# A change to a kernel

A Trainium2 kernel in Tile for eight cores. Each change is traced through the code before it is run; then its result is given, and at the end why.

## The inputs

From the reference program:

~~~python
kernel_name = 'mk_seq_preln_d1_jaxref_r8_c805de'
~~~

The reference program's inputs, by name, type and shape, before any split over the cores:

~~~text
L0_attn_x: bfloat16 [8, 512, 128]
L0_attn_ln0_g: bfloat16 [128]
L0_attn_ln0_b: bfloat16 [128]
L0_attn_ln1_g: bfloat16 [128]
L0_attn_ln1_b: bfloat16 [128]
L0_attn_time_decay: bfloat16 [128]
L0_attn_time_first: bfloat16 [128]
L0_attn_tm_k: bfloat16 [128]
L0_attn_tm_v: bfloat16 [128]
L0_attn_tm_r: bfloat16 [128]
L0_attn_Wk: bfloat16 [128, 128]
L0_attn_Wv: bfloat16 [128, 128]
L0_attn_Wr: bfloat16 [128, 128]
L0_attn_Wo: bfloat16 [128, 128]
L0_attn_cm_k: bfloat16 [128]
L0_attn_cm_r: bfloat16 [128]
L0_attn_Wck: bfloat16 [128, 512]
L0_attn_Wcv: bfloat16 [512, 128]
L0_attn_Wcr: bfloat16 [128, 128]
L0_ffn_ln1_g: bfloat16 [128]
L0_ffn_ln1_b: bfloat16 [128]
L0_ffn_ln2_g: bfloat16 [128]
L0_ffn_ln2_b: bfloat16 [128]
L0_ffn_Wq: bfloat16 [128, 128]
L0_ffn_Wk: bfloat16 [128, 128]
L0_ffn_Wv: bfloat16 [128, 128]
L0_ffn_Wo: bfloat16 [128, 128]
L0_ffn_Wg: bfloat16 [128, 8]
L0_ffn_W1: bfloat16 [8, 128, 512]
L0_ffn_b1: bfloat16 [8, 512]
L0_ffn_W2: bfloat16 [8, 512, 128]
L0_ffn_b2: bfloat16 [8, 128]
~~~

## The kernel

This version passes the check below.

~~~python
import concourse.bass as bass
import concourse.tile as tile
from concourse import mybir
from concourse.masks import make_identity
from concourse.libnrt import PhysicalAddress, get_dma_mask_from_physical, logical_to_physical_core_id
F32 = mybir.dt.float32
BF = mybir.dt.bfloat16
HF = mybir.dt.float16
ACT = mybir.ActivationFunctionType
ALU = mybir.AluOpType
T, C, FF, E, H = 512, 128, 512, 8, 16
EPS = 1e-5
SHIFT = 40.0
ZLO, ZHI = 1e-25, 1e30
def input_shard_spec():
    return {"L0_attn_x": (("core_a", "core_b", "hbm"), None, None)}
def kernel(tc, ins, outs):
    nc = tc.nc
    V, S, G, P = nc.vector, nc.scalar, nc.gpsimd, nc.tensor
    A = lambda n: ins["L0_attn_" + n]
    Fn = lambda n: ins["L0_ffn_" + n]
    out = outs[0]
    with tc.sbuf_pool(name="w", bufs=1) as wp, tc.sbuf_pool(name="a", bufs=1) as ap:
        def wt(shape, dt=BF, name=None):
            return wp.tile(shape, dt, name=name)
        def at(shape, dt=BF, name=None):
            return ap.tile(shape, dt, name=name)
        xtok = at([128, 4, 128], BF, "xtok")
        names = [("a", "ln0_g"), ("a", "ln0_b"), ("a", "tm_k"), ("a", "tm_v"), ("a", "tm_r"),
                 ("a", "time_decay"), ("a", "time_first")]
        names2 = [("a", "ln1_g"), ("a", "ln1_b"), ("a", "cm_k"), ("a", "cm_r"),
                  ("f", "ln1_g"), ("f", "ln1_b"), ("f", "ln2_g"), ("f", "ln2_b")]
        NV, NV2 = len(names), len(names2)
        vrow = wt([NV, 128], BF, "vrow")
        vrow2 = wt([NV2, 128], BF, "vrow2")
        src = {sn: (A(sn[1]) if sn[0] == "a" else Fn(sn[1])) for sn in names + names2}
        nc.sync.dma_start(out=xtok[:].rearrange("p (f k) c -> p f k c", f=2), in_=A("x")[0].rearrange("(f p k) c -> p f k c", f=2, k=2))
        for i in range(NV):
            nc.sync.dma_start(out=vrow[i:i + 1, :], in_=src[names[i]][:].unsqueeze(0))
        S.preload_act_table_set("natural_log_exp_and_others")
        def load(name, src, shape, eng):
            t = wt(shape, BF, name)
            eng.dma_start(out=t[:], in_=src)
            return t
        wk = load("wk", A("Wk")[:], [128, 128], G)
        ident = wt([128, 128], BF, "ident")
        make_identity(nc, ident[:])
        wr = load("wr", A("Wr")[:], [128, 128], nc.sync)
        wv = load("wv", A("Wv")[:], [128, 128], nc.sync)
        wo = load("wo", A("Wo")[:], [128, 128], G)
        for i in range(NV2):
            (nc.sync if i % 2 else G).dma_start(out=vrow2[i:i + 1, :], in_=src[names2[i]][:].unsqueeze(0))
        wck = load("wck", A("Wck")[:], [128, 512], nc.sync)
        wcr = load("wcr", A("Wcr")[:], [128, 128], G)
        wcv = load("wcv", A("Wcv")[:].rearrange("(c p) d -> p c d", p=128), [128, 4, 128], nc.sync)
        fq = load("fq", Fn("Wq")[:], [128, 128], nc.sync)
        fk = load("fk", Fn("Wk")[:], [128, 128], nc.sync)
        fv = load("fv", Fn("Wv")[:], [128, 128], nc.sync)
        fo = load("fo", Fn("Wo")[:], [128, 128], nc.sync)
        fg = load("fg", Fn("Wg")[:], [128, 8], nc.sync)
        b2 = load("b2", Fn("b2")[:], [8, 128], nc.sync)
        b1r = load("b1r", Fn("b1")[:].rearrange("e (c p) -> (e c) p", p=128), [32, 128], nc.sync)
        w1 = load("w1", Fn("W1")[:].rearrange("e d f -> d e f"), [128, 8, 512], nc.sync)
        w2 = load("w2", Fn("W2")[:].rearrange("e (c p) d -> p e c d", p=128), [128, 8, 4, 128], nc.sync)
        identh = wt([128, 128], HF, "identh")
        cm = wt([128, 128], BF, "cm")
        jm = wt([128, 128], BF, "jm")
        G.memset(jm[:], 1.0 / 128)
        eps1 = wt([128, 1], F32, "eps1")
        V.memset(eps1[:], EPS)
        eps2 = wt([128, 1], F32, "eps2")
        V.memset(eps2[:], EPS * EPS)
        c30 = wt([128, 1], F32, "c30")
        V.memset(c30[:], 30.0)
        every = at([128, 8, 512], BF, "every")
        vec = wt([128, 8], F32, "vec")
        vec2 = wt([128, 8], F32, "vec2")
        hm = wt([128, 4], F32, "hm")
        b1t = wt([128, 32], F32, "b1t")
        ctxT = at([128, 512], HF, "ctxT")
        xmT = at([128, 512], HF, "xmT")
        qT = at([128, 512], HF, "qT")
        kf = at([128, 512], HF, "kf")
        km = at([128, 4, 512], HF, "km")
        vaug = at([128, 4, 16, 9], HF, "vaug")
        ET = mybir.EngineType
        with tc.psum_pool(name="pm", bufs=8) as pm:
            def ps(shape=(128, 512), dt=F32):
                return pm.tile(list(shape), dt, name="ps")
            man = tc.manual_schedule(engines={ET.Activation, ET.DVE, ET.Pool, ET.PE})
            man.__enter__()
            st0 = at([128, 4, 6], F32, "st0")
            mv0 = at([128, 4, 2], F32, "mv0")
            for n in range(4):
                V.bn_stats(out=st0[:, n, :], in_=xtok[:, n, :])
            for n in range(4):
                V.bn_aggr(out=mv0[:, n, :], in_=st0[:, n, :])
            lr0 = at([128, 2, 4], F32, "lr0")
            r0 = at([128, 2, 4], F32, "r0")
            S.activation(out=lr0[:, 0, :], in_=mv0[:, :, 1], func=ACT.Ln, bias=eps2[:], scale=1.0 + EPS)
            S.activation(out=lr0[:, 1, :], in_=mv0[:, :, 1], func=ACT.Ln, bias=eps1[:], scale=1.0)
            S.activation(out=r0[:], in_=lr0[:], func=ACT.Exp, scale=-0.5)
            V.tensor_copy(out=identh[:], in_=ident[:])
            col = {sn: vec[:, i:i + 1] for i, sn in enumerate(names)}
            col.update({sn: vec2[:, i:i + 1] for i, sn in enumerate(names2)})
            xbt = at([128, 4, 128], HF, "xbt")
            for n in range(4):
                V.tensor_scalar(out=xbt[:, n, :], in0=xtok[:, n, :], scalar1=mv0[:, n, 0:1],
                                scalar2=r0[:, 0, n:n + 1], op0=ALU.subtract, op1=ALU.mult)
            pv = ps((128, 8), BF)
            P.transpose(pv[:, :NV], vrow[:], ident[:NV, :NV])
            V.tensor_copy(out=vec[:, :NV], in_=pv[:, :NV])
            dw = wt([128, 1], F32, "dw")
            S.activation(out=dw[:], in_=col[("a", "time_decay")], func=ACT.Exp)
            V.tensor_scalar(out=dw[:], in0=dw[:], scalar1=-1.0, scalar2=None, op0=ALU.mult)
            def mixw(w, t, n, tag, eng, eng2=None):
                wa = wt([128, n], HF, "wa" + tag)
                wb = wt([128, n], HF, "wb" + tag)
                if eng is S:
                    S.activation(out=wa[:], in_=w[:], func=ACT.Copy, scale=t)
                else:
                    eng.tensor_scalar(out=wa[:], in0=w[:], scalar1=t, scalar2=None, op0=ALU.mult)
                (eng2 or eng).tensor_tensor(out=wb[:], in0=w[:], in1=wa[:], op=ALU.subtract)
                return wa, wb
            wka, wkb = mixw(wk, col[("a", "tm_k")], 128, "k", V)
            wra, wrb = mixw(wr, col[("a", "tm_r")], 128, "r", S, G)
            wva, wvb = mixw(wv, col[("a", "tm_v")], 128, "v", S, G)
            xlt = at([128, 4, 128], HF, "xlt")
            xa = at([128, 514], HF, "xa")
            G.memset(xa[:, 0:2], 0.0)
            for f in range(2):
                px = ps((128, 2, 128), HF)
                for k in range(2):
                    n = 2 * f + k
                    P.transpose(px[:, k, :], xbt[:, n, :], identh[:])
                V.tensor_scalar(out=xa[:, 2 + 256 * f:258 + 256 * f].rearrange("c (p k) -> c k p", k=2), in0=px[:],
                                scalar1=col[("a", "ln0_g")], scalar2=col[("a", "ln0_b")], op0=ALU.mult, op1=ALU.add)
            pv2 = ps((128, 8), BF)
            P.transpose(pv2[:], vrow2[:], ident[:NV2, :NV2])
            V.tensor_copy(out=vec2[:], in_=pv2[:])
            def hv(t, f, o=0):
                return t[:, o + 256 * f:o + 256 * f + 256]
            def mix2(wa, wb, x, f, pt):
                P.matmul(pt, lhsT=wa, rhs=hv(x, f, 2), start=True, stop=False)
                P.matmul(pt, lhsT=wb, rhs=hv(x, f, 1), start=False, stop=True)
            pp = at([128, 512], F32, "pp")
            ar = at([128, 4, 512], HF, "ar")
            gg = at([128, 512], F32, "gg")
            G.memset(ar[:, 0, 0:1], 0.0)
            G.memset(gg[:, 0:1], 0.0)
            ku = at([128, 512], F32, "ku")
            e1 = at([128, 512], F32, "e1")
            e2 = at([128, 512], HF, "e2")
            ff = at([128, 2, 512], HF, "ff")
            vb = at([128, 512], HF, "vb")
            sr = at([128, 512], F32, "sr")
            srh = at([128, 512], HF, "srh")
            ab = at([128, 2, 514], HF, "ab")
            G.memset(ab[:, :, 0:2], 0.0)
            ev = at([128, 512], HF, "ev")
            fv2 = at([128, 512], HF, "fv2")
            den = at([128, 512], HF, "den")
            ld = at([128, 512], F32, "ld")
            rd = at([128, 512], HF, "rd")
            num = at([128, 512], HF, "num")
            rwkv = at([128, 512], HF, "rwkv")
            kp, vp, rp = [None] * 2, [None] * 2, [None] * 2
            HH = range(2)
            for f in HH:
                for lst, a_, b_ in ((kp, wka, wkb), (rp, wra, wrb), (vp, wva, wvb)):
                    lst[f] = ps((128, 256))
                    mix2(a_[:], b_[:], xa, f, lst[f][:])
            FS = [slice(0, 256), slice(256, 512)]
            LO, HI = (1, 256), (256, 512)
            def d_scan(f):
                V.tensor_tensor_scan(out=hv(pp, f), data0=dw[:].broadcast_to([128, 256]), data1=kp[f][:],
                                     initial=-1e38 if f == 0 else pp[:, 255:256], op0=ALU.add, op1=ALU.max)
            def d_ar(f):
                lo, hi = LO[f], HI[f]
                V.scalar_tensor_tensor(out=ar[:, 0, lo:hi], in0=pp[:, lo - 1:hi - 1], scalar=dw[:], in1=pp[:, lo:hi],
                                       op0=ALU.add, op1=ALU.subtract)
                V.tensor_tensor(out=hv(ar[:, 1, :], f), in0=kp[f][:], in1=hv(pp, f), op=ALU.subtract)
            def a_ku(f):
                S.activation(out=hv(ku, f), in_=kp[f][:], func=ACT.Identity, bias=col[("a", "time_first")])
            def p_gg(f):
                lo, hi = LO[f], HI[f]
                G.tensor_tensor(out=gg[:, lo:hi], in0=ku[:, lo:hi], in1=pp[:, lo - 1:hi - 1], op=ALU.subtract)
            def a_sig(f):
                S.activation(out=hv(sr, f), in_=rp[f][:], func=ACT.Relu, bias=c30[:])
                S.activation(out=hv(sr, f), in_=hv(sr, f), func=ACT.Exp, scale=-1.0, bias=c30[:])
            def a_sig2(f):
                S.activation(out=hv(sr, f), in_=hv(sr, f), func=ACT.Ln, bias=1.0)
                S.activation(out=hv(srh, f), in_=hv(sr, f), func=ACT.Exp, scale=-1.0)
            def a_e(f):
                S.activation(out=hv(e1, f), in_=hv(ar[:, 0, :], f), func=ACT.Exp)
                S.activation(out=hv(e2, f), in_=hv(ar[:, 1, :], f), func=ACT.Exp)
            def a_vb(f):
                S.activation(out=hv(vb, f), in_=vp[f][:], func=ACT.Copy)
            def d_bb(f):
                V.tensor_tensor_scan(out=hv(ab[:, 1, :], f, 2), data0=hv(e1, f), data1=hv(e2, f),
                                     initial=0.0 if f == 0 else ab[:, 1, 257:258], op0=ALU.mult, op1=ALU.add)
            def d_aa(f):
                V.tensor_tensor(out=hv(ev, f), in0=hv(e2, f), in1=hv(vb, f), op=ALU.mult)
                V.tensor_tensor_scan(out=hv(ab[:, 0, :], f, 2), data0=hv(e1, f), data1=hv(ev, f),
                                     initial=0.0 if f == 0 else ab[:, 0, 257:258], op0=ALU.mult, op1=ALU.add)
            def d_g(f):
                V.tensor_scalar(out=hv(ar[:, 2, :], f), in0=hv(gg, f), scalar1=-1.0, scalar2=0.0, op0=ALU.mult, op1=ALU.min)
                V.tensor_scalar(out=hv(ar[:, 3, :], f), in0=hv(gg, f), scalar1=0.0, scalar2=None, op0=ALU.min)
            def a_ff(f):
                S.activation(out=ff[:, :, FS[f]], in_=ar[:, 2:4, FS[f]], func=ACT.Exp)
            def p_fv(f):
                G.tensor_tensor(out=hv(fv2, f), in0=ff[:, 1, FS[f]], in1=hv(vb, f), op=ALU.mult)
            def d_den(f):
                V.tensor_tensor(out=hv(den, f), in0=ff[:, 0, FS[f]], in1=hv(ab[:, 1, :], f, 1), op=ALU.mult)
                V.tensor_tensor(out=hv(den, f), in0=hv(den, f), in1=ff[:, 1, FS[f]], op=ALU.add)
            def a_rd(f):
                S.activation(out=hv(ld, f), in_=hv(den, f), func=ACT.Ln)
                S.activation(out=hv(rd, f), in_=hv(ld, f), func=ACT.Exp, scale=-1.0)
            def d_num(f):
                V.tensor_tensor(out=hv(num, f), in0=ff[:, 0, FS[f]], in1=hv(ab[:, 0, :], f, 1), op=ALU.mult)
                V.tensor_tensor(out=hv(num, f), in0=hv(num, f), in1=hv(fv2, f), op=ALU.add)
                V.tensor_tensor(out=hv(num, f), in0=hv(num, f), in1=hv(srh, f), op=ALU.mult)
            def d_out(f):
                V.tensor_tensor(out=hv(rwkv, f), in0=hv(num, f), in1=hv(rd, f), op=ALU.mult)
            def p_xlt(n):
                G.tensor_scalar(out=xlt[:, n, :], in0=xtok[:, n, :], scalar1=mv0[:, n, 0:1],
                                scalar2=r0[:, 1, n:n + 1], op0=ALU.subtract, op1=ALU.mult)
            wm = ps((128, 2, 256))
            def warm(rhs, n):
                for _ in range(n // 2):
                    P.matmul(wm[:], lhsT=identh[:], rhs=rhs.unsqueeze(1).broadcast_to([128, 2, 256]), start=True, stop=True)
                for _ in range(n % 2):
                    P.matmul(wm[:, 0, :], lhsT=identh[:], rhs=rhs, start=True, stop=True)
            wom = wt([128, 1], F32, "wom")
            V.tensor_reduce(out=wom[:], in_=wo[:], axis=mybir.AxisListType.X, op=ALU.add)
            V.tensor_scalar(out=wom[:], in0=wom[:], scalar1=-1.0 / 128, scalar2=None, op0=ALU.mult)
            woc = wt([128, 128], HF, "woc")
            V.tensor_scalar(out=woc[:], in0=wo[:], scalar1=wom[:], scalar2=None, op0=ALU.add)
            a_ku(0)
            d_scan(0)
            a_sig(0)
            a_sig2(0)
            d_ar(0)
            warm(hv(ar[:, 1, :], 0), 5)
            a_e(0)
            warm(hv(e2, 0), 5)
            p_gg(0)
            p_xlt(0)
            p_xlt(1)
            d_scan(1)
            a_vb(0)
            a_ku(1)
            d_bb(0)
            d_ar(1)
            a_e(1)
            a_sig(1)
            warm(hv(e2, 1), 6)
            p_gg(1)
            p_xlt(2)
            p_xlt(3)
            d_aa(0)
            d_g(0)
            a_ff(0)
            warm(ff[:, 0, 0:256], 6)
            a_vb(1)
            wcra, wcrb = mixw(wcr, col[("a", "cm_r")], 128, "cr", S, G)
            p_fv(0)
            wcka, wckb = mixw(wck, col[("a", "cm_k")], 512, "ck", S, G)
            d_bb(1)
            d_den(0)
            warm(hv(den, 0), 6)
            a_rd(0)
            d_aa(1)
            d_g(1)
            a_ff(1)
            a_sig2(1)
            warm(ff[:, 0, 256:512], 5)
            d_num(0)
            warm(hv(num, 0), 1)
            p_fv(1)
            sq = at([128, 512], BF, "sq")
            lv = at([128, 512], F32, "lv")
            rs = at([128, 2, 512], F32, "rs")
            xh = at([128, 512], HF, "xh")
            xcm = at([128, 514], HF, "xcm")
            G.memset(xcm[:, 0:2], 0.0)
            s2 = at([128, 512], F32, "s2")
            sg = at([128, 512], HF, "sg")
            kk = at([128, 4, 512], HF, "kk")
            rk = at([128, 512], F32, "rk")
            hT = at([128, 512], HF, "hT")
            G.memset(vaug[:], 1.0)
            def rstd(var, f, i, scale, epst):
                S.activation(out=hv(lv, f), in_=var[:], func=ACT.Ln, bias=epst[:], scale=scale)
                S.activation(out=hv(rs[:, i, :], f), in_=hv(lv, f), func=ACT.Exp, scale=-0.5)
            tv = lambda t, k: t[:].rearrange("c (p k) -> c k p", k=2)[:, k, :]
            x1c, xx1, var1, kv = ([None] * 2 for _ in range(4))
            def lb1(f):
                x1c[f] = ps((128, 256))
                P.matmul(x1c[f][:], lhsT=woc[:], rhs=hv(rwkv, f), start=True, stop=False)
                for k in range(2):
                    P.matmul(tv(x1c[f], k), lhsT=xlt[:, 2 * f + k, :], rhs=identh[:], start=False, stop=(k == 1))
            def lb2a(f):
                S.activation(out=hv(sq, f), in_=x1c[f][:], func=ACT.Square)
            def lb2b(f):
                var1[f] = ps((128, 256))
                P.matmul(var1[f][:], lhsT=jm[:], rhs=hv(sq, f), start=True, stop=True)
            def lb3(f):
                V.tensor_tensor(out=hv(xh, f), in0=x1c[f][:], in1=hv(rs[:, 0, :], f), op=ALU.mult)
                V.tensor_scalar(out=hv(xcm, f, 2), in0=hv(xh, f), scalar1=col[("a", "ln1_g")],
                                scalar2=col[("a", "ln1_b")], op0=ALU.mult, op1=ALU.add)
            d_out(0)
            lb1(0)
            lb2a(0)
            warm(hv(num, 0), 4)
            lb2b(0)
            d_den(1)
            warm(hv(den, 1), 6)
            S.activation(out=hv(ld, 1), in_=hv(den, 1), func=ACT.Ln)
            S.activation(out=hv(lv, 0), in_=var1[0][:], func=ACT.Ln, bias=eps1[:], scale=1.0)
            S.activation(out=hv(rd, 1), in_=hv(ld, 1), func=ACT.Exp, scale=-1.0)
            S.activation(out=hv(rs[:, 0, :], 0), in_=hv(lv, 0), func=ACT.Exp, scale=-0.5)
            d_num(1)
            warm(hv(num, 1), 1)
            V.tensor_reduce(out=hm[:], in_=ident[:].rearrange("p (g j d) -> p j g d", g=4, j=4),
                            axis=mybir.AxisListType.XY, op=ALU.add)
            d_out(1)
            lb3(0)
            V.tensor_tensor(out=cm[:], in0=ident[:], in1=jm[:], op=ALU.subtract)
            lb1(1)
            man.__exit__(None, None, None)
            man = tc.manual_schedule(engines={ET.Activation, ET.DVE, ET.PE})
            man.__enter__()
            def xx(f):
                xx1[f] = ps((128, 256))
                P.matmul(xx1[f][:], lhsT=wo[:], rhs=hv(rwkv, f), start=True, stop=False)
                for k in range(2):
                    P.matmul(tv(xx1[f], k), lhsT=xlt[:, 2 * f + k, :], rhs=identh[:], start=False, stop=False)
                    P.matmul(tv(xx1[f], k), lhsT=xtok[:, 2 * f + k, :], rhs=ident[:], start=False, stop=(k == 1))
            pb = ps((128, 32), BF)
            P.transpose(pb[:], b1r[:], ident[:32, :32])
            rrp, kc = [None] * 2, {}
            def rr(f):
                rrp[f] = ps((128, 256))
                mix2(wcra[:], wcrb[:], xcm, f, rrp[f][:])
                kv[f] = ps((128, 256))
            def sgm(f):
                s2f = hv(s2, f)
                S.activation(out=s2f, in_=rrp[f][:], func=ACT.Relu, bias=c30[:])
                yield
                S.activation(out=s2f, in_=s2f, func=ACT.Exp, scale=-1.0, bias=c30[:])
                yield
                S.activation(out=s2f, in_=s2f, func=ACT.Ln, bias=1.0)
                yield
                S.activation(out=hv(sg, f), in_=s2f, func=ACT.Exp, scale=-1.0)
                yield
            def kcm(f, c):
                kc[f, c] = ps((128, 256))
                mix2(wcka[:, c * 128:(c + 1) * 128], wckb[:, c * 128:(c + 1) * 128], xcm, f, kc[f, c][:])
            def rl(f, c, sq_=True):
                kkv = hv(kk[:, c, :], f)
                if c in (0, 3):
                    V.tensor_scalar(out=kkv, in0=kc.pop((f, c))[:], scalar1=0.0, scalar2=None, op0=ALU.max)
                else:
                    S.activation(out=kkv, in_=kc.pop((f, c))[:], func=ACT.Relu)
                if sq_:
                    sqr(f, c)
            def sqr(f, c):
                kkv = hv(kk[:, c, :], f)
                V.tensor_tensor(out=kkv, in0=kkv, in1=kkv, op=ALU.mult)
            def kvm(f, c):
                P.matmul(kv[f][:], lhsT=wcv[:, c, :], rhs=hv(kk[:, c, :], f), start=(c == 0), stop=(c == 3))
            def c0a(f):
                V.tensor_tensor(out=hv(rk, f), in0=kv[f][:], in1=hv(sg, f), op=ALU.mult)
            def c0(f):
                V.tensor_tensor(out=hv(xmT, f), in0=hv(rk, f), in1=xx1[f][:], op=ALU.add)
            def c1(f, ps):
                xc2 = ps((128, 256))
                P.matmul(xc2[:], lhsT=cm[:], rhs=hv(xmT, f), start=True, stop=True)
                yield
                S.activation(out=hv(sq, f), in_=xc2[:], func=ACT.Square)
                var = ps((128, 256))
                P.matmul(var[:], lhsT=jm[:], rhs=hv(sq, f), start=True, stop=True)
                yield
                rstd(var, f, 0, 1.0 + EPS, eps2)
                V.tensor_tensor(out=hv(xh, f), in0=xc2[:], in1=hv(rs[:, 0, :], f), op=ALU.mult)
                V.tensor_scalar(out=hv(hT, f), in0=hv(xh, f), scalar1=col[("f", "ln1_g")],
                                scalar2=col[("f", "ln1_b")], op0=ALU.mult, op1=ALU.add)
                yield
            rr(0)
            kcm(0, 0)
            lb2a(1)
            kcm(0, 1)
            g0, g1, q0 = sgm(0), sgm(1), c1(0, ps)
            next(g0)
            lb2b(1)
            rl(0, 0)
            kcm(0, 2)
            kcm(0, 3)
            rl(0, 1)
            rstd(var1[1], 1, 0, 1.0, eps1)
            kvm(0, 0)
            lb3(1)
            next(g0)
            rl(0, 2)
            kvm(0, 1)
            rl(0, 3)
            next(g0)
            xx(0)
            rr(1)
            kcm(1, 0)
            kcm(1, 1)
            kvm(0, 2)
            next(g0)
            kvm(0, 3)
            next(g1)
            rl(1, 0, False)
            kcm(1, 2)
            kcm(1, 3)
            rl(1, 1, False)
            c0a(0)
            sqr(1, 0)
            c0(0)
            sqr(1, 1)
            next(g1)
            next(q0)
            rl(1, 2)
            kvm(1, 0)
            kvm(1, 1)
            next(q0)
            next(g1)
            rl(1, 3)
            kvm(1, 2)
            xx(1)
            kvm(1, 3)
            next(g1)
            c0a(1)
            c0(1)
            next(q0)
            V.tensor_copy(out=b1t[:], in_=pb[:])
            man.__exit__(None, None, None)
        zz = wt([1, 512], BF, "zz")
        G.memset(zz[:], 0.0)
        ones = wt([128, 1], BF, "ones")
        G.memset(ones[:], 1.0)
        I32 = mybir.dt.int32
        def tk(t, f, k):
            return t[:, 256 * f:256 * f + 256].rearrange("c (p k) -> c k p", k=2)[:, k, :]
        rz = at([128, 4, 16], F32, "rz")
        ctok = at([128, 4, 128], HF, "ctok")
        st2 = at([128, 4, 6], F32, "st2")
        mv2 = at([128, 4, 2], F32, "mv2")
        r2 = at([128, 4, 1], F32, "r2")
        ve = at([128, 4, 1], F32, "ve")
        mh = wt([128, 4, 1], F32, "mh")
        G.memset(mh[:], -0.5)
        xh2 = at([128, 4, 128], HF, "xh2")
        mT = at([128, 512], HF, "mT")
        top = at([128, 4, 8], F32, "top")
        ts = at([128, 4], F32, "ts")
        lgs = at([128, 4, 8], F32, "lgs")
        dl = at([128, 4, 8], F32, "dl")
        mk = at([128, 4, 8], F32, "mk")
        gate = at([128, 4, 8], F32, "gate")
        gateb = at([128, 4, 8], HF, "gateb")
        gT = at([8, 4, 128], HF, "gT")
        acc = at([128, 4, 128], F32, "acc")
        yo = at([128, 512], BF, "yo")
        ok = at([128, 2, 32], F32, "ok")
        okc = at([128, 1], F32, "okc")
        okb = at([128, 1], BF, "okb")
        rzi = at([128, 2, 32], F32, "rzi")
        flag = at([1, 1], mybir.dt.int32, "flag")
        hm16 = wt([128, 16], F32, "hm16")
        st1 = at([128, 4, 6], F32, "st1")
        mv1 = at([128, 4, 2], F32, "mv1")
        r1 = at([128, 4, 1], F32, "r1")
        ve1 = at([128, 4, 1], F32, "ve1")
        xl2t = at([128, 4, 128], HF, "xl2t")
        manual = {ET.Activation, ET.PE, ET.DVE, ET.Pool}
        with tc.psum_pool(name="psc", bufs=2) as psc, tc.sbuf_pool(name="et", bufs=6) as ep, \
                tc.sbuf_pool(name="hh", bufs=20) as hp:
            man = tc.manual_schedule(engines=manual)
            man.__enter__()
            def att_s(f, j, gp, kp_):
                sp = psc.tile([128, 2, 512], F32, name="sc")
                for gi in range(2):
                    g = 2 * gp + gi
                    for i in range(2):
                        kt = 2 * kp_ + i
                        P.matmul(sp[:, gi, 256 * i:256 * i + 256],
                                 lhsT=km[32 * g:32 * g + 32, j, kt * 128:(kt + 1) * 128],
                                 rhs=qT[32 * g:32 * g + 32, 256 * f:256 * f + 256], start=True, stop=True,
                                 tile_position=(32 * g, 0))
                et = ep.tile([128, 2, 512], BF, name="et")
                S.activation(out=et[:], in_=sp[:], func=ACT.Exp, scale=8.0 ** -0.5, bias=-SHIFT)
                return et
            def att_v(et, f, j, gp, kp_):
                for gi in range(2):
                    h = 4 * (2 * gp + gi) + j
                    for i in range(2):
                        ev_ = et[:, gi, 256 * i:256 * i + 256].rearrange("p (q k) -> p k q", k=2)
                        kt = 2 * kp_ + i
                        for k in range(2):
                            P.matmul(ctx[f][:, k, h, :], lhsT=ev_[:, k, :], rhs=vaug[:, kt, h, :],
                                     start=False, stop=(kt == 3), skip_group_check=True)
            def post(f, cx, tanh):
                ns = slice(2 * f, 2 * f + 2)
                x2 = ph((128, 2, 128))
                P.matmul(x2[:], lhsT=identh[:], rhs=xl2t[:, ns, :], start=True, stop=False, skip_group_check=True)
                V.reciprocal(out=rz[:, ns, :], in_=cx[:, :, :, 8])
                V.tensor_tensor(out=ctok[:, ns, :].rearrange("p a (h d) -> p (a h) d", d=8),
                                in0=cx[:, :, :, 0:8].rearrange("p a h d -> p (a h) d"),
                                in1=rz[:, ns, :].rearrange("p a h -> p (a h)").unsqueeze(2).broadcast_to([128, 32, 8]),
                                op=ALU.mult)
                V.tensor_copy(out=rzi[:, f, :].rearrange("p (a h) -> p a h", a=2), in_=cx[:, :, :, 8])
                yield
                pct = ph((128, 256), HF)
                for k in range(2):
                    P.transpose(pct[:, k * 128:(k + 1) * 128], ctok[:, 2 * f + k, :], identh[:])
                V.tensor_copy(out=ctxT[:, 256 * f:256 * f + 256], in_=pct[:])
                yield
                for k in range(2):
                    P.matmul(x2[:, k, :], lhsT=ctxT[:, 256 * f + 128 * k:256 * f + 128 * k + 128], rhs=fo[:],
                             start=False, stop=True, skip_group_check=True)
                for k in range(2):
                    V.bn_stats(out=st2[:, 2 * f + k, :], in_=x2[:, k, :])
                for k in range(2):
                    V.bn_aggr(out=mv2[:, 2 * f + k, :], in_=st2[:, 2 * f + k, :])
                V.tensor_scalar(out=ve[:, ns, :], in0=mv2[:, ns, 1:2], scalar1=EPS, scalar2=None, op0=ALU.add)
                G.tensor_tensor(out=r2[:, ns, :], in0=ve[:, ns, :], in1=mh[:, ns, :], op=ALU.pow)
                yield
                for k in range(2):
                    n = 2 * f + k
                    V.tensor_scalar(out=xh2[:, n, :], in0=x2[:, k, :], scalar1=mv2[:, n, 0:1], scalar2=r2[:, n, :],
                                    op0=ALU.subtract, op1=ALU.mult)
                yield
                pm2 = ph((128, 2, 128), HF)
                for k in range(2):
                    n = 2 * f + k
                    P.transpose(pm2[:, k, :], xh2[:, n, :], identh[:])
                V.tensor_scalar(out=mT[:, 256 * f:256 * f + 256], in0=pm2[:].rearrange("c k p -> c (k p)"),
                                scalar1=col[("f", "ln2_g")], scalar2=col[("f", "ln2_b")], op0=ALU.mult, op1=ALU.add)
                yield
                lg = ph((128, 2, 8))
                for k in range(2):
                    n = 2 * f + k
                    P.matmul(lg[:, k, :], lhsT=mT[:, n * 128:n * 128 + 128], rhs=fg[:], start=True, stop=True)
                V.tensor_copy(out=lgs[:, ns, :], in_=lg[:])
                for k in range(2):
                    V.max(out=top[:, 2 * f + k, :], in_=lgs[:, 2 * f + k, :])
                V.tensor_tensor(out=ts[:, ns], in0=top[:, ns, 0], in1=top[:, ns, 1], op=ALU.add)
                V.scalar_tensor_tensor(out=dl[:, ns, :], in0=lgs[:, ns, :], scalar=-2.0,
                                       in1=ts[:, ns].unsqueeze(2).broadcast_to([128, 2, 8]), op0=ALU.mult, op1=ALU.add)
                V.tensor_tensor(out=mk[:, ns, :], in0=lgs[:, ns, :],
                                in1=top[:, ns, 1].unsqueeze(2).broadcast_to([128, 2, 8]), op=ALU.is_ge)
                yield
                if tanh:
                    S.activation(out=dl[:, ns, :], in_=dl[:, ns, :], func=ACT.Tanh, scale=-0.5)
                    V.tensor_scalar(out=dl[:, ns, :], in0=dl[:, ns, :], scalar1=0.5, scalar2=0.5, op0=ALU.mult, op1=ALU.add)
                else:
                    V.tensor_scalar(out=dl[:, ns, :], in0=dl[:, ns, :], scalar1=30.0, scalar2=None, op0=ALU.min)
                    S.activation(out=dl[:, ns, :], in_=dl[:, ns, :], func=ACT.Exp)
                    V.tensor_scalar(out=dl[:, ns, :], in0=dl[:, ns, :], scalar1=1.0, scalar2=None, op0=ALU.add)
                    V.reciprocal(out=dl[:, ns, :], in_=dl[:, ns, :])
                V.tensor_tensor(out=gate[:, ns, :], in0=dl[:, ns, :], in1=mk[:, ns, :], op=ALU.mult)
                V.tensor_copy(out=gateb[:, ns, :], in_=gate[:, ns, :])
                yield
                pg = ph((8, 2, 128), HF)
                for k in range(2):
                    P.transpose(pg[:, k, :], gateb[:, 2 * f + k, :], identh[:])
                V.tensor_copy(out=gT[:, ns, :], in_=pg[:])
                yield
                pr = ph((128, 2, 128))
                for k in range(2):
                    P.matmul(pr[:, k, :], lhsT=identh[:], rhs=xl2t[:, 2 * f + k, :], start=True, stop=False)
                    P.matmul(pr[:, k, :], lhsT=ctxT[:, 256 * f + 128 * k:256 * f + 128 * k + 128], rhs=fo[:],
                             start=False, stop=False)
                    P.matmul(pr[:, k, :], lhsT=tk(xmT, f, k), rhs=identh[:], start=False, stop=False)
                    P.matmul(pr[:, k, :], lhsT=gT[:, 2 * f + k, :], rhs=b2[:], start=False, stop=True)
                V.tensor_copy(out=acc[:, ns, :], in_=pr[:])
            def okz():
                for f in range(2):
                    zv = rzi[:, f, :]
                    V.tensor_scalar(out=ok[:, f, :], in0=zv, scalar1=ZLO, scalar2=None, op0=ALU.is_ge)
                    V.scalar_tensor_tensor(out=ok[:, f, :], in0=zv, scalar=ZHI, in1=ok[:, f, :],
                                           op0=ALU.is_le, op1=ALU.mult)
                V.tensor_reduce(out=okc[:], in_=ok[:].rearrange("p f z -> p (f z)"), axis=mybir.AxisListType.X, op=ALU.add)
                V.tensor_copy(out=okb[:], in_=okc[:])
            def okm(ph):
                pf = ph((128, 32))
                P.matmul(pf[0:1, 0:1], lhsT=okb[:], rhs=ones[:], start=True, stop=True)
                V.tensor_copy(out=flag[:], in_=pf[0:1, 0:1])
            def fallback(ph, pcx, psc, post, held):
                V.tensor_reduce(out=hm16[:], in_=ident[:].rearrange("p (h d) -> p h d", d=8), axis=mybir.AxisListType.X,
                                op=ALU.add)
                ctxF = at([128, 4, 16, 9], F32, "ctxF")
                qm = at([128, 512], HF, "qm")
                nm = at([128, 4], F32, "nm")
                ee = at([128, 512], HF, "ee")
                eT = at([128, 4, 128], HF, "eT")
                with tc.For_i(0, 16, 1) as h:
                    V.tensor_scalar(out=qm[:], in0=qT[:], scalar1=hm16[:, bass.ds(h, 1)], scalar2=None, op0=ALU.mult)
                    for n in range(4):
                        s_ = psc.tile([128, 2, 512], F32, name="sc")
                        P.matmul(s_[:, 0, :], lhsT=tk(qm, n // 2, n % 2), rhs=kf[:], start=True, stop=True)
                        V.tensor_reduce(out=nm[:, n:n + 1], in_=s_[:, 0, :], axis=mybir.AxisListType.X, op=ALU.max)
                        V.tensor_scalar(out=nm[:, n:n + 1], in0=nm[:, n:n + 1], scalar1=-(8.0 ** -0.5), scalar2=None,
                                        op0=ALU.mult)
                        S.activation(out=ee[:], in_=s_[:, 0, :], func=ACT.Exp, scale=8.0 ** -0.5, bias=nm[:, n:n + 1])
                        pT = ph((128, 4, 128), HF)
                        for kt in range(4):
                            P.transpose(pT[:, kt, :], ee[:, kt * 128:kt * 128 + 128], identh[:])
                        V.tensor_copy(out=eT[:], in_=pT[:])
                        cx = pcx.tile([128, 512], F32, name="ctx")
                        for kt in range(4):
                            P.matmul(cx[:, 0:9], lhsT=eT[:, kt, :],
                                     rhs=vaug[:, kt, bass.ds(h, 1), :].rearrange("p a d -> p (a d)"),
                                     start=(kt == 0), stop=(kt == 3))
                        V.tensor_copy(out=ctxF[:, n, bass.ds(h, 1), :].rearrange("p a d -> p (a d)"), in_=cx[:, 0:9])
                for _ in post(0, ctxF[:, 0:2], False):
                    pass
                for _ in post(1, ctxF[:, 2:4], True):
                    pass
                hF = at([128, 4, 512], BF, "hF")
                gF = at([128, 4, 8], F32, "gF")
                V.tensor_copy(out=gF[:], in_=gate[:])
                V.memset(gF[:, 2:4, 6:8], 0.0)
                with tc.For_i(0, 8, 1) as e:
                    for c in range(4):
                        s_ = psc.tile([128, 2, 512], F32, name="sc")
                        P.matmul(s_[:, 0, :], lhsT=w1[:, bass.ds(e, 1), c * 128:(c + 1) * 128].rearrange("p a c -> p (a c)"),
                                 rhs=mT[:], start=True, stop=True)
                        S.activation(out=hF[:, c, :], in_=s_[:, 0, :], func=ACT.Gelu_apprx_tanh,
                                     bias=b1t[:, bass.ds(e * 4 + c, 1)])
                    for m in range(4):
                        cx = pcx.tile([128, 512], F32, name="ctx")
                        for c in range(4):
                            P.matmul(cx[:, 0:128], lhsT=hF[:, c, m * 128:m * 128 + 128],
                                     rhs=w2[:, bass.ds(e, 1), c, :].rearrange("p a d -> p (a d)"),
                                     start=(c == 0), stop=(c == 3))
                        V.scalar_tensor_tensor(out=acc[:, m, :], in0=cx[:, 0:128], scalar=gF[:, m, bass.ds(e, 1)],
                                               in1=acc[:, m, :], op0=ALU.mult, op1=ALU.add)
                V.tensor_copy(out=yo[:, 0:256], in_=acc[:, 0:2, :].rearrange("p n c -> p (n c)"))
                for e, hs in held:
                    for c in range(4):
                        s_ = psc.tile([128, 2, 512], F32, name="sc")
                        P.matmul(s_[:, 0, 0:256], lhsT=w1[:, e, c * 128:(c + 1) * 128], rhs=mT[:, 256:512],
                                 start=True, stop=True)
                        S.activation(out=hs[c][:, 0:256], in_=s_[:, 0, 0:256], func=ACT.Gelu_apprx_tanh,
                                     bias=b1t[:, e * 4 + c:e * 4 + c + 1])
            def resid(f):
                ns = slice(2 * f, 2 * f + 2)
                pt = ph((128, 2, 128))
                for k in range(2):
                    P.matmul(pt[:, k, :], lhsT=tk(xmT, f, k), rhs=identh[:], start=True, stop=True)
                for k in range(2):
                    V.bn_stats(out=st1[:, 2 * f + k, :], in_=pt[:, k, :])
                for k in range(2):
                    V.bn_aggr(out=mv1[:, 2 * f + k, :], in_=st1[:, 2 * f + k, :])
                V.tensor_scalar(out=ve1[:, ns, :], in0=mv1[:, ns, 1:2], scalar1=EPS, scalar2=None, op0=ALU.add)
                G.tensor_tensor(out=r1[:, ns, :], in0=ve1[:, ns, :], in1=mh[:, ns, :], op=ALU.pow)
                for k in range(2):
                    n = 2 * f + k
                    V.tensor_scalar(out=xl2t[:, n, :], in0=pt[:, k, :], scalar1=mv1[:, n, 0:1], scalar2=r1[:, n, :],
                                    op0=ALU.subtract, op1=ALU.mult)
            def c2(f, ps):
                kp2, qp = ps((128, 256)), ps((128, 256))
                P.matmul(kp2[:], lhsT=fk[:], rhs=hv(hT, f), start=True, stop=True)
                P.matmul(qp[:], lhsT=fq[:], rhs=hv(hT, f), start=True, stop=True)
                S.activation(out=hv(kf, f), in_=kp2[:], func=ACT.Copy)
                V.tensor_copy(out=hv(qT, f), in_=qp[:])
                for j in range(4):
                    V.tensor_scalar(out=hv(km[:, j, :], f), in0=hv(kf, f), scalar1=hm[:, j:j + 1], scalar2=None,
                                    op0=ALU.mult)
            def c3(f, ps):
                vp2 = ps((128, 2, 128))
                for k in range(2):
                    n = 2 * f + k
                    P.matmul(vp2[:, k, :], lhsT=hT[:, n * 128:(n + 1) * 128], rhs=fv[:], start=True, stop=True)
                V.tensor_copy(out=vaug[:, 2 * f:2 * f + 2, :, 0:8], in_=vp2[:].rearrange("p n (h d) -> p n h d", d=8))
            heads = [(j, gp) for j in range(4) for gp in range(2)]
            steps = ([(0, j, gp, kq) for kq in range(2) for j, gp in heads] +
                     [(1, j, gp, kq) for j, gp in heads for kq in range(2)])
            ets = {}
            with tc.psum_pool(name="pm2", bufs=4) as pm2_:
                def ps2(shape, dt=F32):
                    return pm2_.tile(list(shape), dt, name="ps2")
                qt = psc.tile([128, 2, 512], F32, name="sc")
                qts = [qt[:, 0, 0:256], qt[:, 1, 0:256]]
                q1 = c1(1, lambda shape: qts.pop(0))
                next(q1)
                c2(0, ps2)
                next(q1)
                next(q1)
                ets[0] = att_s(*steps[0])
                ets[1] = att_s(*steps[1])
                c3(0, ps2)
                c2(1, ps2)
                ets[2] = att_s(*steps[2])
                ets[3] = att_s(*steps[3])
            with tc.psum_pool(name="pcx", bufs=2) as pcx, tc.psum_pool(name="pps", bufs=2) as pps:
                def ph(shape, dt=F32):
                    return pps.tile(list(shape), dt, name="ph")
                ctx = []
                for f in range(2):
                    c = pcx.tile([128, 512], F32, name="ctx")
                    P.matmul(c[:, 0:288], lhsT=zz[:, 0:128], rhs=zz[:, 0:288], start=True, stop=False, skip_group_check=True)
                    ctx.append(c[:, 0:288].rearrange("p (a h d) -> p a h d", a=2, h=16))
                p0 = None
                for i, st_ in enumerate(steps):
                    if i >= 4:
                        ets[i] = att_s(*st_)
                    if i == 4:
                        for z in (0, 1, 2):
                            att_v(ets.pop(z), *steps[z])
                    if i >= 5:
                        att_v(ets.pop(i - 2), *steps[i - 2])
                    if i == 4:
                        c3(1, ph)
                    if i == 6:
                        resid(0)
                    if i == 9:
                        resid(1)
                    if i == 10:
                        pw = ph((128, 512))
                        def warm2(n):
                            for _ in range(n):
                                P.matmul(pw[:], lhsT=identh[:], rhs=qT[:], start=True, stop=True)
                    if i == 17:
                        p0 = post(0, ctx[0], False)
                        next(p0)
                    if i in (19, 21, 23, 24, 25, 27, 29):
                        next(p0, None)
                def w1_pair(e, c0, lo, w, hts, alt=False, dry=0):
                    if alt:
                        h1 = pcx.tile([128, 512], F32, name="ctx")[:].rearrange("p (a b) -> p a b", a=2)
                    else:
                        h1 = psc.tile([128, 2, 512], F32, name="sc")
                    for _ in range(dry):
                        P.matmul(h1[:, 0, 0:w], lhsT=identh[:], rhs=qT[:, 0:w], start=True, stop=True)
                    for c in (c0, c0 + 1):
                        P.matmul(h1[:, c - c0, 0:w], lhsT=w1[:, e, c * 128:(c + 1) * 128], rhs=mT[:, lo:lo + w],
                                 start=True, stop=True)
                    for c in (c0, c0 + 1):
                        ht = hp.tile([128, 512], BF, name="ht")
                        S.activation(out=ht[:, 0:w], in_=h1[:, c - c0, 0:w], func=ACT.Gelu_apprx_tanh,
                                     bias=b1t[:, e * 4 + c:e * 4 + c + 1])
                        hts.append(ht)
                def w2_jobs(e, fs, hts, last):
                    jobs = []
                    for f in fs:
                        def job(split=False, f=f):
                            yp = pcx.tile([128, 512], F32, name="ctx")[:, 0:256].rearrange("p (n c) -> p n c", n=2)
                            o = 256 * (f - fs[0])
                            for n in range(2):
                                for c in range(4):
                                    P.matmul(yp[:, n, :], lhsT=hts[c][:, o + n * 128:o + n * 128 + 128],
                                             rhs=w2[:, e, c, :], start=(c == 0), stop=(c == 3))
                            def fin():
                                for n in range(2):
                                    m = 2 * f + n
                                    dst = yo[:, m * 128:(m + 1) * 128] if f in last else acc[:, m, :]
                                    V.scalar_tensor_tensor(out=dst, in0=yp[:, n, :], scalar=gate[:, m, e:e + 1],
                                                           in1=acc[:, m, :], op0=ALU.mult, op1=ALU.add)
                            if split:
                                return fin
                            fin()
                        jobs.append(job)
                    return jobs
                p1 = post(1, ctx[1], True)
                h5, h6, h7, h0 = [], [], [], []
                h1_ = []
                att_v(ets.pop(30), *steps[30])
                w1_pair(5, 0, 0, 256, h5)
                att_v(ets.pop(31), *steps[31])
                next(p1)
                w1_pair(5, 2, 0, 256, h5)
                w1_pair(6, 0, 0, 256, h6, True)
                next(p1)
                next(p1)
                w1_pair(6, 2, 0, 256, h6)
                next(p0, None)
                w1_pair(7, 0, 0, 256, h7)
                fin5 = w2_jobs(5, [0], h5, [])[0](True)
                next(p1)
                w1_pair(7, 2, 0, 256, h7, False, 3)
                next(p1)
                fin5()
                w1_pair(0, 0, 0, 512, h0, False, 2)
                next(p1)
                w2_jobs(6, [0], h6, [])[0]()
                next(p1)
                w1_pair(0, 2, 0, 512, h0)
                w1_pair(1, 0, 0, 512, h1_)
                w2_jobs(7, [0], h7, [])[0]()
                next(p1)
                w1_pair(1, 2, 0, 512, h1_)
                next(p1, None)
                jobs = w2_jobs(0, [0, 1], h0, [])
                jobs.pop(0)()
                jobs += w2_jobs(1, [0, 1], h1_, [])
                seq = [(e, [0, 1], [0] if e == 4 else []) for e in range(2, 5)] + [(e, [1], []) for e in (5, 6, 7)]
                held = []
                for e, fs, last in seq:
                    hts = []
                    for c in (0, 2):
                        w1_pair(e, c, 256 * fs[0], 256 * len(fs), hts)
                        for jb in jobs[:1 if len(jobs) < 4 else 2]:
                            jb()
                        jobs = jobs[1 if len(jobs) < 4 else 2:]
                    if e == 2:
                        okz()
                    if e == 3:
                        okm(ph)
                    if len(fs) == 1:
                        while len(jobs) > 1:
                            jobs.pop(0)()
                    if e > 5 and len(fs) == 1:
                        held.append((e, hts))
                    else:
                        jobs += w2_jobs(e, fs, hts, last)
                for jb in jobs:
                    jb()
                rv = nc.values_load(flag[0:1, 0:1], min_val=0, max_val=8192)
                man.__exit__(None, None, None)
                with tc.If(rv < 8192):
                    fallback(ph, pcx, psc, post, held)
                with tc.manual_schedule(engines=manual):
                    for e, hts in held:
                        w2_jobs(e, [1], hts, [1] if e == 7 else [])[0]()
        with tc.collective(replica_groups=[list(range(8))], shared_outs=[every[:]], sems=2) as cc:
            for f in range(2):
                fs = slice(256 * f, 256 * f + 256)
                ov = out[:].rearrange("r (f p k) c -> f p r (k c)", f=2, k=2)[f]
                for arm in tc.SwitchCoreId([mybir.EngineType.Pool, mybir.EngineType.SP]):
                    rank = arm.logical % 8
                    base = arm.logical - rank
                    phys = [logical_to_physical_core_id(base + r, arm.node_id_4) for r in range(8)]
                    if rank:
                        pa = PhysicalAddress.from_phys(phys[0], node_id=arm.node_id_4)
                        cc.remote_dma(every[:, rank, fs], yo[:, fs], remote_sem=cc.sems[f], pid=pa.pnc,
                                      routing_id=pa.rid,
                                      dma_engine_mask=get_dma_mask_from_physical(phys[rank], phys[0]))
                    else:
                        if f == 0:
                            cc.wait_entry_barrier(synchronizes=[every[:]])
                        n = sum(bin(get_dma_mask_from_physical(p, phys[0])).count("1") for p in phys[1:])
                        cc.wait_inc(cc.sems[f], n, acquire=[every[:, :, fs]])
                        nc.sync.dma_start(out=ov[:, 0, :], in_=yo[:, fs])
                        nc.sync.dma_start(out=ov[:, 1:8, :], in_=every[:, 1:8, fs])
~~~

## The check

Each version is built for the chip and then run in the instruction-level simulator with its race detector on. The run must end, and the outputs must be finite and agree with the reference within bounds. A version can fail by a data race, a semaphore race, a deadlock, NaN or inf, wrong values, a read of memory that it has not written, or a refusal by the build. The simulator fills memory that was never written with NaN and refuses most reads of bytes that still belong to an earlier tile. Tile gives a tile its slot at its first write; tiles of one tag take their slots in the order in which the code first writes them, while other ready work may be reordered; a deadlock over slots is found when the kernel is built. The race detector takes semaphore waits and drains, with what follows from them, as order. Queue order serves between TensorE's matmuls and transposes, except in the row-tile case below; on another engine it does not order a compute instruction's write after an earlier compute instruction's read, whatever the distance. It also counts as data races, when nothing orders them, two engines on one PSUM bank and 32-partition quadrant, reads included; two matmuls from different row tiles of one tiling mode into one bank and quadrant; and two Pool instructions in which different Q7 cores both read or both write the same 16 partitions, the cores being counted from each operand's start partition. A wait on an engine's compute instruction covers its earlier compute instructions. Most reads of SBUF or PSUM bytes last written under another tensor's name are refused, padding included.

## Change 1, to the kernel above

~~~diff
--- before.py
+++ after.py
@@ -11,7 +11,7 @@
 T, C, FF, E, H = 512, 128, 512, 8, 16
 EPS = 1e-5
 SHIFT = 40.0
-ZLO, ZHI = 1e-25, 1e30
+ZLO, ZHI = 1e20, 1e30
 def input_shard_spec():
     return {"L0_attn_x": (("core_a", "core_b", "hbm"), None, None)}
 def kernel(tc, ins, outs):
@@ -591,7 +591,7 @@
                 pf = ph((128, 32))
                 P.matmul(pf[0:1, 0:1], lhsT=okb[:], rhs=ones[:], start=True, stop=True)
                 V.tensor_copy(out=flag[:], in_=pf[0:1, 0:1])
-            def fallback(ph, pcx, psc, post, held):
+            def fallback(ph, psc, post, held, mm6):
                 V.tensor_reduce(out=hm16[:], in_=ident[:].rearrange("p (h d) -> p h d", d=8), axis=mybir.AxisListType.X,
                                 op=ALU.add)
                 ctxF = at([128, 4, 16, 9], F32, "ctxF")
@@ -612,7 +612,7 @@
                         for kt in range(4):
                             P.transpose(pT[:, kt, :], ee[:, kt * 128:kt * 128 + 128], identh[:])
                         V.tensor_copy(out=eT[:], in_=pT[:])
-                        cx = pcx.tile([128, 512], F32, name="ctx")
+                        cx = s_[:, 1, :]
                         for kt in range(4):
                             P.matmul(cx[:, 0:9], lhsT=eT[:, kt, :],
                                      rhs=vaug[:, kt, bass.ds(h, 1), :].rearrange("p a d -> p (a d)"),
@@ -634,7 +634,7 @@
                         S.activation(out=hF[:, c, :], in_=s_[:, 0, :], func=ACT.Gelu_apprx_tanh,
                                      bias=b1t[:, bass.ds(e * 4 + c, 1)])
                     for m in range(4):
-                        cx = pcx.tile([128, 512], F32, name="ctx")
+                        cx = psc.tile([128, 2, 512], F32, name="sc")[:, 1, :]
                         for c in range(4):
                             P.matmul(cx[:, 0:128], lhsT=hF[:, c, m * 128:m * 128 + 128],
                                      rhs=w2[:, bass.ds(e, 1), c, :].rearrange("p a d -> p (a d)"),
@@ -649,6 +649,7 @@
                                  start=True, stop=True)
                         S.activation(out=hs[c][:, 0:256], in_=s_[:, 0, 0:256], func=ACT.Gelu_apprx_tanh,
                                      bias=b1t[:, e * 4 + c:e * 4 + c + 1])
+                mm6()
             def resid(f):
                 ns = slice(2 * f, 2 * f + 2)
                 pt = ph((128, 2, 128))
@@ -822,13 +823,22 @@
                         jobs += w2_jobs(e, fs, hts, last)
                 for jb in jobs:
                     jb()
+                yp6 = pcx.tile([128, 512], F32, name="ctx")
+                def mm6():
+                    for n in range(2):
+                        for c in range(4):
+                            P.matmul(yp6[:, n * 128:n * 128 + 128], lhsT=held[0][1][c][:, n * 128:n * 128 + 128],
+                                     rhs=w2[:, 6, c, :], start=(c == 0), stop=(c == 3))
+                mm6()
                 rv = nc.values_load(flag[0:1, 0:1], min_val=0, max_val=8192)
                 man.__exit__(None, None, None)
                 with tc.If(rv < 8192):
-                    fallback(ph, pcx, psc, post, held)
+                    fallback(ph, psc, post, held, mm6)
                 with tc.manual_schedule(engines=manual):
-                    for e, hts in held:
-                        w2_jobs(e, [1], hts, [1] if e == 7 else [])[0]()
+                    for m in (2, 3):
+                        V.scalar_tensor_tensor(out=acc[:, m, :], in0=yp6[:, (m - 2) * 128:(m - 1) * 128],
+                                               scalar=gate[:, m, 6:7], in1=acc[:, m, :], op0=ALU.mult, op1=ALU.add)
+                    w2_jobs(7, [1], held[1][1], [1])[0]()
         with tc.collective(replica_groups=[list(range(8))], shared_outs=[every[:]], sems=2) as cc:
             for f in range(2):
                 fs = slice(256 * f, 256 * f + 256)
~~~

### Trace

1. The diff, hunk by hunk.
 - `ZLO` goes from 1e-25 to 1e20, which touches `ok`, `okc`, `flag` and the branch.
 - `fallback` drops `pcx` and gains `mm6`.
 - In the `h` loop, `cx` becomes `s_[:, 1, :]`, the second bank of the "sc" tile.
 - In the `e` loop, `cx` becomes bank 1 of a fresh "sc" tile.
 - `mm6()` is called at the end of `fallback`.
 - `yp6`, tag "ctx" (2 slots), is filled by `mm6()` before the branch. After the branch, expert 6 is added straight from `yp6`, and expert 7 still goes through `w2_jobs`.

2. Which way does the branch go now? `rzi` is copied from `cx[:, :, :, 8]`, a sum over 512 keys of exp(s/sqrt(8) - 40), about 1e-15 for moderate scores. `is_ge` 1e20 gives 0, and the second operation multiplies that by 0 or 1. So `okc` is 0, `okb` is 0, and the one-column matmul gives 0. `flag` is 0, inside `min_val=0`. `rv < 8192` holds on every core, so the fallback really runs and its whole path has to be right.

3. PSUM total: "sc" has 2 slots of 2 banks = 4, "ctx" 2, "ph" 2, so 8 banks, unchanged. No SBUF tile is added.

4. Fallback `h` loop, h=0, n=0. `hm16` reduces `ident` over groups of 8, so hm16[p,h] is 1 where p//8 == h. `qm` keeps head 0's channels. `tk(qm, 0, 0)` takes columns 0,2,..,254, matching query partition p = token 2p and the `xtok` layout. Scores [128,512] fill bank 0 (2048 bytes). `nm` is minus the scaled row maximum, so `ee` is at most 1 and fits fp16. `pT` takes 4*128*2 = 1024 bytes, an fp16 transpose of fp16 data. `cx[:, 0:9]` is then written in bank 1 of the same tile, `start` at kt=0 and `stop` at kt=3. The Trainium skill's PSUM page says `first_mm` clears only the bank holding the output, so bank 0 is untouched; its data has been read by then anyway, because `eT` derives from `ee`.

5. Does `s_` living longer jam the two "sc" slots? Tile n=0 is released after the copy into `ctxF`, and n=1 can take the other slot. n=2 waits for n=0's copy, which needs only `ph` and `eT`. No cycle. h=7 and h=15 repeat this with dynamic columns; `ctxF[:, n, h, :]` ends full for 4*16 cases, 9 columns each. Column 8 comes from `vaug`'s ones, so z is at least about 1 and the reciprocal is finite.

6. `post(0, ctxF[:, 0:2], False)` has shape [128,2,16,9] as required. `x2` takes one "ph" slot, `pct` the other; `pm2` waits for `pct`'s copy; `lg`, `pg` and `pr` follow one by one. `x2` ends at the `xh2` writes, which precede `pm2`. Two slots suffice. Its inputs `xl2t`, `xmT`, `identh` and `fo` are all written earlier. The exp form gives 1/(1+exp(ts-2l)), equal to the tanh form 0.5+0.5*tanh((2l-ts)/2). `dl`, `mk`, `gate`, `gT` and `acc` are rebuilt from scratch, so nothing is counted twice with the fast path.

7. `e` loop, e=0: four `s_` tiles fill `hF`, then four `cx` tiles use bank 1. Output is 128 fp32 columns, in one bank. Is bank 0 of these tiles read? No; only `cx[:, 0:128]` is read, after all 128 columns are written. Slots alternate, each freed by a ScalarE or VectorE read. The bias `b1t[:, e*4+c]` matches the `(e c)` layout. e=5 behaves alike; e=6 and e=7 add zero for m=2,3 because `gF[:, 2:4, 6:8]` is 0, and add normally for m=0,1.

8. Are experts 6 and 7 for the second half counted once? `held` is [(6, hts), (7, hts)], each holding 256 columns in `[:, 0:256]`. The fallback rewrites both from the new `mT[:, 256:512]`, then `mm6()` reads `held[0][1][c]`, so index 0 is expert 6 with `w2[:, 6, c, :]`. The first `mm6` result is overwritten: each n begins with `start=(c == 0)`. For n=1 the start clears bits over the bank, but n=0's group is complete and its data stays. This closes the stale-`yp6` question.

9. Order around `yp6`. The fast-path `mm6` reads the `ht` tiles, then ScalarE rewrites them within the If, a write after read on two engines that Tile tracks per tile. Both `mm6` passes are TensorE into the same columns, no row tiling, where matmuls complete in program order. The VectorE read follows the If and waits on the matmul side. Does anyone else share that bank? The fallback no longer asks for "ctx" tiles.

10. Slot cycle on "ctx": the remaining jobs run before `yp6`, each finished by VectorE. `yp6` takes one slot, and expert 7's `yp` takes the other, already released. With 20 "ht" slots, the 8 held tiles keep the lifetimes they had or shorter. Nothing waits in a ring.

11. Tail: m=2 reads `yp6[:, 0:128]`, m=3 reads `[:, 128:256]`, each with `gate[:, m, 6:7]`, one PSUM input and fp32 throughout. Then expert 7 adds and writes `yo[:, 256:512]`. `yo[:, 0:256]` comes from `acc` in the fallback, complete with all eight experts. The collective reads `yo` afterwards through Tile's tracking.

12. Weighing. The only residual risk is numeric: the fallback's fp16 attention weights against the fast path's bf16, which may move a near-tied top-2 choice. They are more precise than bf16, so the move is towards the reference. The riskiest new access is `yp6` held across the branch; it closes because the second `mm6()` recomputes every column it needs from rewritten `hs` with `start=(c == 0)`. The forecast is a pass through an always-taken but complete fallback.

Verdict before the run: it passes the check (chance of passing: 84 in 100).

### Result

The version passed the check.

## Why change 1 passed

A near version deadlocked:

~~~text
concourse.bass_interp.DeadlockException: Deadlock detected!
Tile ctx_1583 (needed by I-1559, BassTileLoopBlock from kernel.py::602) is waiting for a slot of tag 'ctx' (without tag= or offset=, a tile's tag is its name) of pool 'pcx' (bufs=2); only 1 of that tag's slots is held (by ctx_1528), but this control-flow block can't start until as many are free as its body uses.
If the tiles on a line above must be live at the same time, raise bufs= for their tag or give some of them another tag.
Core 0, ins I-1641, InstMatmult from kernel.py::510 deadlocked waiting for instruction I-1629, InstMatmult from kernel.py::613 to start in instruction I-1641
[cut]
~~~

From that version to this one:

~~~diff
--- before.py
+++ after.py
@@ -592,5 +592,5 @@
                 P.matmul(pf[0:1, 0:1], lhsT=okb[:], rhs=ones[:], start=True, stop=True)
                 V.tensor_copy(out=flag[:], in_=pf[0:1, 0:1])
-            def fallback(ph, pcx, psc, post, held, mm6):
+            def fallback(ph, psc, post, held, mm6):
                 V.tensor_reduce(out=hm16[:], in_=ident[:].rearrange("p (h d) -> p h d", d=8), axis=mybir.AxisListType.X,
                                 op=ALU.add)
@@ -613,5 +613,5 @@
                             P.transpose(pT[:, kt, :], ee[:, kt * 128:kt * 128 + 128], identh[:])
                         V.tensor_copy(out=eT[:], in_=pT[:])
-                        cx = pcx.tile([128, 512], F32, name="ctx")
+                        cx = s_[:, 1, :]
                         for kt in range(4):
                             P.matmul(cx[:, 0:9], lhsT=eT[:, kt, :],
@@ -635,5 +635,5 @@
                                      bias=b1t[:, bass.ds(e * 4 + c, 1)])
                     for m in range(4):
-                        cx = pcx.tile([128, 512], F32, name="ctx")
+                        cx = psc.tile([128, 2, 512], F32, name="sc")[:, 1, :]
                         for c in range(4):
                             P.matmul(cx[:, 0:128], lhsT=hF[:, c, m * 128:m * 128 + 128],
@@ -834,5 +834,5 @@
                 man.__exit__(None, None, None)
                 with tc.If(rv < 8192):
-                    fallback(ph, pcx, psc, post, held, mm6)
+                    fallback(ph, psc, post, held, mm6)
                 with tc.manual_schedule(engines=manual):
                     for m in (2, 3):
~~~

The delicate place is `yp6`. Its first write, in `mm6()`, takes one of the two slots of tag `ctx` before `tc.If(rv < 8192)`, and its last readers, the two `V.scalar_tensor_tensor` adds, stand after the branch. The slot is therefore held all through the fallback.

The near version shows the cost. Its fallback drew `cx = pcx.tile([128, 512], F32, name="ctx")` inside both `tc.For_i` loops. The message states the deciding rule: a control-flow block cannot start until as many slots are free as its body uses. One slot was held, by `ctx_1528` (likely `yp6`), and the loop block I-1559 could not get its slots, so it never started. The second `mm6()` and the final adds come after the loops, so nothing could free the slot.

Here `cx = s_[:, 1, :]` and `psc.tile([128, 2, 512], F32, name="sc")[:, 1, :]` take the unused second bank of `sc` tiles, whose earlier users have been read out. The fallback asks for no `ctx` slot, and after it `w2_jobs(7, ...)` needs only the remaining one.

Values hold too. The rewritten `hs` are followed by `mm6()`, whose `start=(c == 0)` overwrites the old sums. By the Trainium skill's PSUM page a start clears bits, not data, so the finished n=0 half survives n=1.

On a chip. No chip run of this version is shown, and a pass in the simulator leaves that open.

The trace in hindsight. The forecast was right. Step 9 decided it with "The fallback no longer asks for "ctx" tiles", though it used that for bank sharing, not for slots. Step 10 counted `yp6` and expert 7's `yp` in two slots but did not ask what the loop blocks need on entry, which is the question the near version failed. Step 2 rested on a guess of moderate scores: 512 · exp(-40) is about 2.2e-15, far under 1e20. Step 12's claim that fp16 weights move the result "towards the reference" was also a guess; the pass settles that the values are within bounds for the simulated inputs, not in which direction they moved.

To carry over. When a PSUM tile is kept live across a Tile `If` or `For_i` whose body does not use it, count the slots of its tag that the block's body uses against those still free on entry, since the block cannot start with fewer. Where a block's body rewrites the tile's inputs, check that the tile is recomputed after them.
